# A change to a kernel

A Trainium2 kernel in raw Bass. Each change is traced through the code before it is run; then its result is given, and at the end why.

## The inputs

The reference program's inputs, by name, type and shape:

~~~text
L0_attn_x: float32 [1, 2048, 512]
L0_attn_Wq: float32 [512, 512]
L0_attn_Wk: float32 [128, 512]
L0_attn_Wv: float32 [128, 512]
L0_attn_Wo: float32 [512, 512]
L0_ffn_router_w: float32 [512, 64]
L0_ffn_router_bias: float32 [64]
L0_ffn_wg: float32 [64, 512, 128]
L0_ffn_wu: float32 [64, 512, 128]
L0_ffn_wd: float32 [64, 128, 512]
L0_ffn_swg: float32 [2, 512, 512]
L0_ffn_swu: float32 [2, 512, 512]
L0_ffn_swd: float32 [2, 512, 512]
L0_c: float32 [1, 512]
L0_wmod: float32 [512, 3072]
~~~

## The kernel

This version passes the check below. Parts that the changes do not touch are left out, as marked.

~~~python
from contextlib import ExitStack
import concourse.bass as bass
from concourse import mybir
F32 = mybir.dt.float32
BF16 = mybir.dt.bfloat16
I32 = mybir.dt.int32
U32 = mybir.dt.uint32
ALU = mybir.AluOpType
ACT = mybir.ActivationFunctionType
AX = mybir.AxisListType
P = 128
T, C = 2048, 512
NT = T // P
KC = C // P
HS, NH, NKV = 32, 16, 4
HPG = NH // NKV
SINK = 4
WT = 3
E, F, TOPK = 64, 128, 4
SH, HC = 2, 4
MAXT = 128
SLOTS = MAXT * P
# ... lines 23 to 28 stand in the diff
class Chain:
    def __init__(self, eng, sem, base=0):
        self.eng, self.sem, self.base, self.n = eng, sem, base, 0
    def step(self, ins):
        ins.then_inc(self.sem, 1)
        self.n += 1
    def last(self):
        self.eng.wait_ge(self.sem, self.base + self.n)
def wait(eng, sem, value):
    if not (isinstance(value, int) and value <= 0):
        eng.wait_ge(sem, value)
def hold(eng, g):
    eng.sem_inc(g["s_held"][eng.engine.name], 1)
def rsqrt(dve, ch, out, var, tmp):
# ... lines 43 to 48 left out
    for _ in range(3):
# ... lines 50 to 59 left out
def build_kernel(nc, x, Wq, Wk, Wv, Wo, router_w, router_bias, wg, wu, wd, swg, swu, swd, cvec, wmod, out):
    stack = ExitStack()
    with stack:
        def sb(name, shape, dt=F32, ctx=stack):
            return ctx.enter_context(nc.sbuf_tensor(name, shape, dt))
        def ps(name, shape, dt=F32, ctx=stack):
            return ctx.enter_context(nc.psum_tensor(name, shape, dt))
        def sem(name):
            return stack.enter_context(nc.semaphore(name))
        x_t = x.rearrange("b (t p) c -> p (b t) c", p=P)
# ... lines 70 to 72 left out
        slot_x = nc.dram_tensor("slot_x", [SLOTS + AHEAD_SLOTS, C], F32, kind="Internal").ap()
        slot_y = nc.dram_tensor("slot_y", [SLOTS, C], F32, kind="Internal").ap()
        X = sb("X", [P, NT, C])
        ident = sb("ident", [P, P])
        ones = sb("ones", [P, P])
        ga_row = sb("ga_row", [P, C])
        gb_row = sb("gb_row", [P, C])
        cb1_row = sb("cb1_row", [P, C])
        sb_row = sb("sb_row", [P, C])
        LG = sb("LG", [P, NT, E])
        EIDX = sb("EIDX", [P, NT, 8])
        GATE = sb("GATE", [P, NT, TOPK])
        POSI = sb("POSI", [P, NT, TOPK], I32)
        tile_expert = nc.dram_tensor("tile_expert", [1, P], I32, kind="Internal").ap()
        eid_row = sb("eid_row", [1, P], I32)
        end_row = sb("end_row", [1, E], I32)
        pairs = sb("pairs", [1, 1], I32)
        s_tile_expert = sem("s_tile_expert")
        s_held = {"DVE": sem("s_held_dve"), "Pool": sem("s_held_pool")}
# ... lines 92 to 97 stand in the diff
            A = lambda name, shape, dt=F32: sb(name, shape, dt, attn)
            WoT = A("WoT", [P, KC, C])
            V = A("V", [P, NT, P])
            Q4 = A("Q4", [P, NH, T], BF16)
# ... lines 102 to 107 stand in the diff
                attention(nc, mid, sb, ps, sem, locals())
        with ExitStack() as tail:
            dispatch(nc, tail, sb, ps, sem, locals())
        with ExitStack() as tail:
            shared_experts(nc, tail, sb, ps, sem, locals())
        with ExitStack() as tail:
            routed_experts(nc, tail, sb, ps, sem, locals())
        with ExitStack() as tail:
# ... lines 116 to 379 stand in the diff
    rt = B("rt2", [P, 2])
    v8 = B("v8", [P, 8])
    i8 = B("i8", [P, 8], U32)
    lgb = B("lgb", [P, E])
    psS = [ps(f"psS{i}", [P, C], F32, ctx) for i in range(2)]
    psT = [ps(f"psTa{i}", [P, C], F32, ctx) for i in range(2)]
    psO = ps("psO", [P, C], F32, ctx)
    psA = ps("psA", [P, C], F32, ctx)
    psX = ps("psX", [P, C], F32, ctx)
    psL = ps("psL", [P, E], F32, ctx)
    (s_mask, s_vs, s_vcur, s_scores, s_masked, s_exp, s_turned, s_copied_a, s_copied_d, s_sinkw, s_sinkt, s_sinkc,
     s_rb, s_pv, s_yu, s_y, s_part, s_proj, s_res, s_x1, s_st, s_xh, s_scaled, s_h2, s_h2w, s_h2t, s_h2c, s_h2tw,
# ... lines 392 to 400 left out
    def ahead(qt, n, by):
        qt, n = qt + (n + by) // NH, (n + by) % NH
        return None if isinstance(qt, int) and qt >= NT else (qt, n)
    def sweep(eng, slot):
        for qt in range(WT):
            for n in range(NH):
                slot(qt, n)
        with eng.Fori(WT, NT - 1) as qt:
            for n in range(NH):
                slot(qt, n)
        for qt in range(NT - 1, NT + 2):
            for n in range(NH):
# ... lines 413 to 426 stand in the diff
                sp.dma_start(g["h2t_cols"][bass.ds(i, 1)].rearrange("a p k n -> p (a k) n"), h2t[:]).then_inc(s_h2tw, 16)
            sp.wait_ge(s_h2w, 16 * NT)
# ... lines 429 to 434 stand in the diff
            def keep(m, lo, n, base, step, mult):
                pool.affine_select(out=mask[:, m, lo:lo + n], in_=mask[:, m, lo:lo + n], compare_op=ALU.is_ge,
                                   fill=-NEG, base=base, pattern=[[step, n]], channel_multiplier=mult).then_inc(s_mask, 1)
            keep(0, 0, P, 0, -1, 1)
# ... lines 439 to 445 left out
            def slot(qt, n):
                j, u = n % HPG, n // HPG
                if n == 2 and tile_in(qt, 0):
# ... lines 449 to 451 left out
                    pool.tensor_copy(Vc[:, 0:w], V[:, bass.ds(qt - (w - 1), w)]).then_inc(s_vcur, 1)
                if j == 3 and tile_in(qt, 0) and shape_of(qt)[3]:
                    G, i = qt * U + u, (qt - SINK_FROM) * U + u
                    wait(pool, s_exp, (G + 1) * HPG)
# ... lines 456 to 458 left out
                    pool.tensor_copy(skP[:, u % 2].rearrange("p (j s) -> p j s", j=HPG),
                                     S[:, b:b + HPG, KW:SW]).then_inc(s_sinkw, 1)
                if n == 8 and tile_in(qt, 1):
                    Xr = X[:, bass.ds(qt - 1, 1)].rearrange("p a c -> p (a c)")
                    wait(pool, s_res, qt)
                    pool.tensor_tensor(Xr, Xr, t1[:], ALU.add).then_inc(s_x1, 1)
                if n == 15 and tile_in(qt, 1):
                    wait(pool, s_xh, qt)
                    pool.tensor_tensor(xh[:], xh[:], g["cb1_row"][:], ALU.mult).then_inc(s_scaled, 1)
# ... lines 468 to 470 left out
                    pool.tensor_tensor(h2[:], xh[:], g["sb_row"][:], ALU.add).then_inc(s_h2, 1)
            sweep(pool, slot)
        @block.tensor
        def _(pe):
# ... lines 475 to 483 left out
            def turn(qt, n):
                wait(pe, s_exp, qt * NH + n + 1)
                wait(pe, (s_copied_a, s_copied_d)[n % 2], qt * (NH // 2) + n // 2)
                for k in range(shape_of(qt)[0] // P):
                    ins = pe.transpose(psT[n % 2][:, k * P:(k + 1) * P], S[:, n % 8, k * P:(k + 1) * P], ident[:])
                ins.then_inc(s_turned, 1)
            def sinks_turn(qt, u):
                if shape_of(qt)[3]:
                    wait(pe, s_sinkw, (qt - SINK_FROM) * U + u + 1)
                    wait(pe, s_y, qt * U + u)
                    pe.transpose(psO[0:HPG * SINK, 2 * P:3 * P], skP[:, u % 2], ident[:]).then_inc(s_sinkt, 1)
            def products(qt, u):
# ... lines 496 to 506 left out
                if sinks:
                    if isinstance(qt, int) and qt == SINK_FROM and u == 0:
                        wait(pe, s_vs, 1 + 16 * HPG)
                    pe.matmul(psO[:, 0:P], Vs[:, u, :], skT[:], start=True, stop=False, skip_group_check=True)
                for k in range(W // P):
                    for j in range(HPG):
                        ins = pe.matmul(psO[j * HS:(j + 1) * HS, 0:P], Vc[:, k, u * HS:(u + 1) * HS],
                                        PT[:, u % 2, j, k * P:(k + 1) * P], start=(k == 0 and not sinks),
                                        stop=(k == W // P - 1), skip_group_check=True)
                ins.then_inc(s_pv, 1)
            def project(qt, u):
                wait(pe, s_y, qt * U + u + 1)
                if u == 0:
                    wait(pe, s_res, qt)
                ins = pe.matmul(psA[:], yT[:, u, :], WoT[:, u, :], start=(u == 0), stop=(u == U - 1))
                ins.then_inc(s_part, 1)
            def slot(qt, n):
# ... lines 524 to 529 stand in the diff
                if j == 0 and tile_in(qt, back):
                    sinks_turn(qt - back, v)
                if j == 1 and tile_in(qt, back):
# ... lines 533 to 536 left out
                if n == 2 and tile_in(qt, 2):
                    wait(pe, s_h2, qt - 1)
                    wait(pe, s_h2c, qt - 2)
                    for k in range(KC):
                        ins = pe.transpose(psX[:, k * P:(k + 1) * P], h2[:, k::KC], ident[:])
                    ins.then_inc(s_h2t, 1)
                if n == 7 and tile_in(qt, 2):
                    wait(pe, s_h2c, qt - 1)
                    wait(pe, s_lgread, qt - 2)
# ... lines 546 to 551 stand in the diff
        @block.scalar
        def _(act):
            def exps(qt, n):
                W, k0, m, sinks = shape_of(qt)
                wait(act, s_masked, qt * NH + n + 1)
                wait(act, s_rb, qt * U + n // HPG - 1)
                w = SW if sinks else W
                act.activation(S[:, n % 8, 0:w], S[:, n % 8, 0:w], ACT.Exp, bias=nm[:, n % 8:n % 8 + 1], scale=-1.0,
                               accum_out=den[:, n % 8:n % 8 + 1]).then_inc(s_exp, 1)
            def copy(qt, n):
                W = shape_of(qt)[0]
                wait(act, s_turned, qt * NH + n + 1)
                wait(act, s_pv, qt * U + n // HPG - 1)
                act.activation(PT[:, (n // HPG) % 2, n % HPG, 0:W], psT[0][:, 0:W], ACT.Copy).then_inc(s_copied_a, 1)
            def slot(qt, n):
# ... lines 567 to 572 left out
                if j == 2 and tile_in(qt, back):
# ... lines 574 to 576 left out
                    act.activation(yU[:, v % 2, :], psO[:, 0:P], ACT.Copy).then_inc(s_yu, 1)
                if n == 4 and tile_in(qt, 2):
# ... lines 579 to 581 left out
                    act.activation(h2t[:].rearrange("p k n -> p (k n)"), psX[:], ACT.Copy).then_inc(s_h2c, 1)
# ... lines 583 to 586 left out
        def _(dve):
# ... lines 588 to 604 left out
            def step(ins):
                ins.then_inc(s_st, 1)
# ... lines 607 to 646 left out
                    dve.tensor_tensor(lgb[:], lg, g["rbias"][:], ALU.add).then_inc(s_top, 1)
# ... lines 648 to 689 left out
                    dve.tensor_tensor(t1[:], psA[:], g["ga_row"][:], ALU.mult).then_inc(s_res, 1)
# ... lines 691 to 699 left out
def dispatch(nc, ctx, sb, ps, sem, g):
    LG, EIDX, GATE, POSI = (g[k] for k in ("LG", "EIDX", "GATE", "POSI"))
    B = lambda name, shape, dt=F32: sb(name, shape, dt, ctx)
# ... lines 703 to 706 left out
    before = B("before", [P, P])
# ... lines 708 to 715 left out
    base = B("base", [P, E])
# ... lines 717 to 725 left out
    psC = ps("psC", [P, E], F32, ctx)
    s_iota, s_bef, s_cnt, s_rank, s_d, s_lk, s_ek, s_eid, s_slots = (
        sem("d_" + n) for n in ("iota", "bef", "cnt", "rank", "d", "lk", "ek", "eid", "slots"))
    s_row = [sem(f"d_row{i}") for i in range(2)]
    s_sent = [sem(f"d_sent{i}") for i in range(2)]
    with nc.Block() as block:
        @block.gpsimd
        def _(pool):
            pool.iota(iota_i[:], pattern=[[1, E]], base=0, channel_multiplier=0).then_inc(s_iota, 1)
            pool.iota(iota_pi[:], pattern=[[0, 1]], base=0, channel_multiplier=1).then_inc(s_iota, 1)
            pool.memset(before[:], 1.0).then_inc(s_bef, 1)
# ... lines 737 to 742 stand in the diff
                pool.wait_ge(s_row[b], 16 * (t // 2 + 1))
                for k in range(TOPK):
                    pool.indirect_dma_start(out=g["slot_x"], out_offset=bass.IndirectOffsetOnAxis(ap=POSI[:, t, k:k + 1], axis=0),
# ... lines 746 to 748 left out
        @block.sync
        def _(sp):
            for t in range(NT):
                b = t % 2
                if t >= 2:
                    sp.wait_ge(s_sent[b], 16 * TOPK * (t // 2))
                sp.dma_start(HR[:, b, :], g["h2_rows"][t]).then_inc(s_row[b], 16)
        @block.scalar
        def _(act):
            act.wait_ge(s_lk, 1)
            act.activation(lk[:], lk[:], ACT.Exp).then_inc(s_ek, 1)
            act.wait_ge(s_eid, 1)
            act.dma_start(g["tile_expert"].rearrange("a p -> p a"), eid_i[:]).then_inc(g["s_tile_expert"], 16)
            act.wait_ge(g["s_tile_expert"], 16)
            act.dma_start(g["eid_row"][:], g["tile_expert"]).then_inc(g["s_tile_expert"], 16)
            act.wait_ge(g["s_tile_expert"], 32)
        @block.tensor
        def _(pe):
            pe.wait_ge(s_cnt, 1)
            pe.wait_ge(s_bef, 2)
            pe.matmul(psC[:], g["ones"][:], MP[:, NT, :], start=True, stop=True).then_inc(s_rank, 1)
            for h in range(2):
                t = slice(h * NT // 2, (h + 1) * NT // 2)
                pe.matmul(psR[h][:], before[:], M[:, t, :], start=True, stop=False)
                pe.matmul(psR[h][:], g["ones"][:], MP[:, t, :], start=False, stop=True).then_inc(s_rank, 1)
        @block.vector
        def _(dve):
# ... lines 776 to 841 left out
def shared_experts(nc, ctx, sb, ps, sem, g):
    X = g["X"]
    B = lambda name, shape, dt=F32: sb(name, shape, dt, ctx)
    GT = 4
# ... lines 846 to 860 left out
    with nc.Block() as block:
        @block.sync
        def _(sp):
            sp.dma_start(WG[:], g["swg"].rearrange("s (p k) h -> p s k h", k=KC)).then_inc(s_w[0], 16)
            sp.dma_start(WU[:], g["swu"].rearrange("s (p k) h -> p s k h", k=KC)).then_inc(s_w[1], 16)
            sp.dma_start(WD[:], g["swd"].rearrange("s (c p) n -> p s c n", p=P)).then_inc(s_w[2], 16)
            for n in range(NG):
                if n >= 2:
                    sp.wait_ge(s_up, NCH * (n - 1))
                for t in range(GT):
                    sp.dma_start(HT[:, n % 2, t], g["h2t_cols"][n * GT + t]).then_inc(s_ht[n % 2], 16)
        @block.tensor
        def _(pe):
# ... lines 874 to 900 left out
        def _(act):
            for i in range(NG * NCH):
                act.wait_ge(s_gate, i + 1)
                if i >= 2:
                    act.wait_ge(s_hid, i - 1)
                act.activation(sg[:, i % 2], psG[i % 2][:], ACT.Silu).then_inc(s_silu, 1)
        @block.vector
        def _(dve):
# ... lines 909 to 921 left out
                    dve.tensor_tensor(tmp[:, i % 2], psY[i % 2][:], g["gb_row"][:], ALU.mult).then_inc(s_add, 1)
        @block.gpsimd
        def _(pool):
            for i in range(NT):
                pool.wait_ge(s_add, i + 1)
                pool.tensor_tensor(X[:, i], X[:, i], tmp[:, i % 2], ALU.add).then_inc(s_t, 1)
def routed_experts(nc, ctx, sb, ps, sem, g):
    B = lambda name, shape, dt=F32: sb(name, shape, dt, ctx)
    RING = 8
    ident = g["ident"]
# ... lines 932 to 937 left out
    hT = B("rhT", [P, 2, P])
# ... lines 939 to 948 left out
    s_wready, s_tr, s_xt, s_gu, s_silu, s_h, s_ht, s_hc, s_down, s_y = (
# ... lines 950 to 953 left out
    def sweep(eng, step, drain):
# ... lines 955 to 968 left out
    with nc.Block() as block:
        @block.gpsimd
        def _(pool):
# ... lines 972 to 1000 left out
        def _(sp):
# ... lines 1002 to 1007 left out
            def step(h, b):
                t = h * 2 + b
                load(t + 2, b)
                if not (isinstance(h, int) and h == 0):
                    store(t - 2, b)
# ... lines 1013 to 1027 left out
        def _(pe):
            def expert(t):
                return pe.value_load(g["eid_row"][0:1, bass.ds(t, 1)], min_val=0, max_val=E - 1)
            def rows(h, t, b):
                pe.wait_ge(s_x[b], 16 * (h + 1))
                wait(pe, s_xt, t - 1)
                for k in range(KC):
                    ins = pe.transpose(psX[b][:, k * P:(k + 1) * P], XT[:, b, k::KC], ident[:])
                ins.then_inc(s_tr, 1)
# ... lines 1037 to 1054 left out
            def step(h, b):
                t = h * 2 + b
                e1 = None if isinstance(h, int) and t == 0 else expert(t - 1)
                e2 = None if isinstance(h, int) and h == 0 else expert(t - 2)
                rows(h, t, b)
                if e2 is not None:
                    hidden(t - 2, b)
                if e1 is not None:
                    gate_up(t - 1, 1 - b, e1)
                if e2 is not None:
                    down(t - 2, b, e2)
# ... lines 1066 to 1075 left out
        def _(act):
            def rows(t, b):
                act.wait_ge(s_tr, t + 1)
                wait(act, s_gu, t - 1)
                act.activation(xT[:, b].rearrange("p k n -> p (k n)"), psX[b][:], ACT.Copy).then_inc(s_xt, 1)
# ... lines 1081 to 1084 left out
            def step(h, b):
                t = h * 2 + b
                rows(t, b)
                if not (isinstance(h, int) and t == 0):
                    silu(t - 1, 1 - b)
# ... lines 1090 to 1093 left out
        def _(dve):
            def mult(t, b):
# ... lines 1096 to 1105 left out
                dve.tensor_tensor(Y[:, b], psY[b][:], g["gb_row"][:], ALU.mult).then_inc(s_y, 1)
            def step(h, b):
                t = h * 2 + b
                if not (isinstance(h, int) and h == 0):
                    hidden(t - 2, b)
                if not (isinstance(h, int) and t == 0):
                    mult(t - 1, 1 - b)
                if not (isinstance(h, int) and h == 0):
                    output(h, t - 2, b)
# ... lines 1115 to 1122 left out
def combine(nc, ctx, sb, ps, sem, g):
    X, GATE, POSI = (g[k] for k in ("X", "GATE", "POSI"))
    B = lambda name, shape, dt=F32: sb(name, shape, dt, ctx)
# ... lines 1126 to 1128 left out
    s_c, s_sum, s_out = (sem("c_" + n) for n in ("c", "sum", "out"))
    with nc.Block() as block:
        @block.gpsimd
        def _(pool):
            for t in range(NT):
                b = t % NB
                wait(pool, s_sum, t - NB + 1)
                for k in range(TOPK):
                    pool.indirect_dma_start(out=YR[:, b, k, :], out_offset=None, in_=g["slot_y"],
                                            in_offset=bass.IndirectOffsetOnAxis(ap=POSI[:, t, k:k + 1], axis=0)).then_inc(s_rows[b], 16)
        @block.vector
        def _(dve):
# ... lines 1141 to 1153 left out
        def _(sp):
            for t in range(NT):
                sp.wait_ge(s_sum, t + 1)
                sp.dma_start(g["out_t"][:, t], X[:, t]).then_inc(s_out, 16)
            sp.wait_ge(s_out, 16 * NT)
# ... lines 1159 to 1172 left out
    for i, (shape, dtype) in enumerate(_OUTS):
# ... lines 1174 to 1179 left out
~~~

## The check

Each version is built for the chip and then run in the instruction-level simulator with its race detector on. The run must end, and the outputs must be finite and agree with the reference within bounds. A version can fail by a data race, a semaphore race, a deadlock, NaN or inf, wrong values, a read of memory that it has not written, or a refusal by the build. The simulator fills memory that was never written with NaN and refuses most reads of bytes that still belong to an earlier tile. The race detector takes semaphore waits and drains, with what follows from them, as order. Queue order serves between TensorE's matmuls and transposes, except in the row-tile case below; on another engine it does not order a compute instruction's write after an earlier compute instruction's read, whatever the distance. It also counts as data races, when nothing orders them, two engines on one PSUM bank and 32-partition quadrant, reads included; two matmuls from different row tiles of one tiling mode into one bank and quadrant; and two Pool instructions in which different Q7 cores both read or both write the same 16 partitions, the cores being counted from each operand's start partition. A wait on an engine's compute instruction covers its earlier compute instructions. Most reads of SBUF or PSUM bytes last written under another tensor's name are refused, padding included.

## Change 1, to the kernel above

~~~diff
--- before.py
+++ after.py
@@ -23,6 +23,8 @@
 AHEAD_SLOTS = 2 * P
 EPS = 1e-5
 NEG = -1e30
+GROUPS = 4
+GT = T // GROUPS
 SCALE = HS ** -0.5
 KW = WT * P
 SW = KW + SINK
@@ -92,6 +94,7 @@
         s_ident = sem("s_ident")
         s_in = [sem(f"s_in{i}") for i in range(10)]
         s_zero = sem("s_zero")
+        s_stacked = [sem(f"s_stacked{i}") for i in range(GROUPS)]
         s_slots_zeroed = sem("s_slots_zeroed")
         attn = ExitStack()
         with attn:
@@ -102,6 +105,8 @@
             K4 = A("K4", [P, NKV, T], BF16)
             rw = A("rw", [P, KC, E])
             rbias = A("rbias", [P, E])
+            QT = A("QT", [P, GROUPS, 2, NKV, GT], BF16)
+            KT = A("KT", [P, GROUPS, 2, GT], BF16)
             with ExitStack() as pro:
                 prologue(nc, pro, sb, ps, sem, locals())
             with ExitStack() as mid:
@@ -116,264 +121,278 @@
             combine(nc, tail, sb, ps, sem, locals())
 def prologue(nc, ctx, sb, ps, sem, g):
     X, V, Q4, K4, WoT = (g[k] for k in ("X", "V", "Q4", "K4", "WoT"))
+    QT, KT = g["QT"], g["KT"]
     ident, ones = g["ident"], g["ones"]
     s_in = g["s_in"]
     B = lambda name, shape, dt=F32: sb(name, shape, dt, ctx)
-    QT = B("QT", [P, 2, NKV, T], BF16)
-    KT = B("KT", [P, 2, T], BF16)
-    room = Q4[:].rearrange("p h t -> p (h t)").bitcast(F32)
-    WqT = room[:, 11264:13312].rearrange("p (k o) -> p k o", k=KC)
-    WkvT = room[:, 13312:14336].rearrange("p (s k o) -> p s k o", s=2, k=KC)
+    WqT = B("WqT", [P, KC, C])
+    WkvT = B("WkvT", [P, 2, KC, P])
+    xh = B("xh", [P, 2, C])
+    hT = B("hT", [P, 2, KC, P])
     cT = B("cT", [P, KC])
     sc = B("sc", [P, KC])
-    scb = room[:, 14336:14848].rearrange("p (k m) -> p k m", k=KC)
     sa_col = B("sa_col", [P, KC])
     ca1_col = B("ca1_col", [P, KC])
-    gtmp = room[:, 14848:15872].rearrange("p (s c) -> p s c", s=2)
     stats = B("stats", [P, NT, 6])
     mv = B("mv", [P, NT, 2])
     rstd = B("rstd", [P, NT])
     rt = B("rt", [P, 2, NT])
-    xh = room[:, 0:1024].rearrange("p (s c) -> p s c", s=2)
-    hT = room[:, 1024:2048].rearrange("p (s k n) -> p s k n", s=2, k=KC)
-    s_c, s_sc, s_scb, s_mod, s_modc, s_wt, s_wtc, s_dve = (
-        sem(n) for n in ("s_c", "s_sc", "s_scb", "s_mod", "s_modc", "s_wt", "s_wtc", "s_pdve"))
+    room = Q4[:].rearrange("p h t -> p (h t)").bitcast(F32)
+    wm = room[:, 0:6 * KC * C].rearrange("p (r k s n) -> p r k s n", r=3, k=KC, s=2)
+    Wqo = room[:, 6 * KC * C:8 * KC * C].rearrange("p (s o c) -> p s o c", s=2, o=KC)
+    room = K4[:].rearrange("p h t -> p (h t)").bitcast(F32)
+    Wkv = room[:, 0:2 * C].rearrange("p (s c) -> p s c", s=2)
+    scb = room[:, 2 * C:3 * C].rearrange("p (k m) -> p k m", k=KC)
+    gtmp = room[:, 3 * C:5 * C].rearrange("p (s c) -> p s c", s=2)
+    s_c, s_sc, s_scb, s_mod, s_modc, s_wt, s_wtc, s_dve, s_xh, s_tr, s_hT, s_q, s_k, s_v, s_hi, s_lo, s_vc, s_ln = (
+        sem("p_" + n) for n in ("c", "sc", "scb", "mod", "modc", "wt", "wtc", "dve", "xh", "tr", "hT", "q", "k", "v",
+                                "hi", "lo", "vc", "ln"))
+    s_wm = [sem(f"p_wm{i}") for i in range(3)]
+    psT = [ps(f"psT{i}", [P, KC, P], F32, ctx) for i in range(2)]
+    psQ = [ps(f"psQ{i}", [P, KC, P], F32, ctx) for i in range(2)]
+    psK = [ps(f"psK{i}", [P, C], F32, ctx) for i in range(2)]
+    psV = [ps(f"psV{i}", [P, C], F32, ctx) for i in range(2)]
+    psW = psT + psQ
     wmod_v = g["wmod"].rearrange("(p k) n -> p k n", k=KC)
-    SECT = 6
-    with ExitStack() as w:
-        wm = room[:, 0:4096].rearrange("p (k s n) -> p k s n", k=KC, s=2)
-        Wqo = room[:, 4096:8192].rearrange("p (s o c) -> p s o c", s=2, o=KC)
-        Wkv = room[:, 8192:9216].rearrange("p (s c) -> p s c", s=2)
-        zeros = room[:, 9216:11264]
-        psW = [ps(f"psW{i}", [P, C], F32, w) for i in range(8)]
-        s_wm = [sem(f"s_wm{i}") for i in range(3)]
-        with nc.Block() as block:
-            @block.sync
-            def _(sp):
-                sp.dma_start(cT[:], g["cvec"].rearrange("b (p k) -> (b p) k", k=KC)).then_inc(s_c, 16)
-                sp.dma_start(wm, wmod_v[:, :, 0:2 * C].rearrange("p k (s n) -> p k s n", s=2)).then_inc(s_wm[0], 16)
-                sp.dma_start(Wqo[:, 0], g["Wq"].rearrange("(o p) c -> p o c", p=P)).then_inc(s_in[0], 16)
-                sp.dma_start(Wkv[:, 0], g["Wk"]).then_inc(s_in[1], 16)
-                sp.dma_start(Wkv[:, 1], g["Wv"]).then_inc(s_in[2], 16)
-                for i in range(4):
-                    sp.dma_start(X[:, 4 * i:4 * i + 4], g["x_t"][:, 4 * i:4 * i + 4]).then_inc(s_in[3 + i], 16)
-                sp.dma_start(Wqo[:, 1], g["Wo"].rearrange("(o p) c -> p o c", p=P)).then_inc(s_in[7], 16)
-                sp.dma_start(g["rw"][:], g["router_w"].rearrange("(p k) e -> p k e", k=KC)).then_inc(s_in[8], 16)
-                sp.dma_start(g["rbias"][:], g["router_bias"].rearrange("(a e) -> a e", a=1).broadcast_to([P, E])).then_inc(s_in[9], 16)
-                for r in range(1, 3):
-                    sp.wait_ge(s_mod, 2 * r)
-                    sp.dma_start(wm, wmod_v[:, :, 2 * r * C:(2 * r + 2) * C].rearrange("p k (s n) -> p k s n", s=2)).then_inc(s_wm[r], 16)
-            @block.gpsimd
-            def _(pool):
-                pool.memset(ident[:], 0.0).then_inc(g["s_ident"], 1)
-                pool.memset(ones[:], 1.0).then_inc(g["s_ident"], 1)
-                pool.wait_ge(g["s_ident"], 2)
-                pool.affine_select(out=ident[:], in_=ident[:], compare_op=ALU.not_equal, fill=1.0, base=0,
-                                   pattern=[[-1, P]], channel_multiplier=1).then_inc(g["s_ident"], 1)
-                pool.memset(zeros, 0.0).then_inc(g["s_zero"], 1)
-                pool.wait_ge(g["s_zero"], 1)
-                slots = g["slot_x"].rearrange("(n p r) c -> n p (r c)", p=P, r=2)
-                for n in range((SLOTS + AHEAD_SLOTS) // (2 * P)):
-                    pool.dma_start(slots[n], zeros[:, 0:2 * C]).then_inc(g["s_slots_zeroed"], 16)
-                pool.wait_ge(g["s_slots_zeroed"], 16 * ((SLOTS + AHEAD_SLOTS) // (2 * P)))
-            @block.scalar
-            def _(act):
-                act.wait_ge(s_c, 16)
-                act.activation(sc[:], cT[:], ACT.Silu).then_inc(s_sc, 1)
-                for n in range(10):
-                    act.wait_ge(s_wt, n + 1)
-                    if n < 4:
-                        dst = WqT[:, n]
-                    elif n < 6:
-                        dst = WkvT[:, n - 4].rearrange("p k o -> p (k o)")
-                    else:
-                        dst = WoT[:, n - 6]
-                    act.activation(dst, psW[n % 4][:], ACT.Copy).then_inc(s_wtc, 1)
-            @block.vector
-            def _(dve):
-                ch = Chain(dve, s_dve)
-                dve.wait_ge(s_sc, 1)
+    TURNS, MODS = 2 * KC + 2, 6
+    XQ = NT // 4
+    def parts(dst, h, b, part):
+        tok = bass.ds(h % (XQ // 2) * (2 * P) + b * P, P)
+        if dst is KT:
+            return dst[:, bass.ds(h // (XQ // 2), 1), part, tok].rearrange("p a n -> p (a n)")
+        return dst[:, bass.ds(h // (XQ // 2), 1), part, :, tok].rearrange("p a g n -> p (a g) n")
+    def sweep(eng, tile):
+        for i in range(2):
+            tile(0, i, i)
+        with eng.Fori(1, NT // 2 - 1) as h:
+            for b in range(2):
+                tile(h, h * 2 + b, b)
+        for i in range(NT - 2, NT):
+            tile(NT // 2 - 1, i, i % 2)
+    with nc.Block() as block:
+        @block.sync
+        def _(sp):
+            def mod_sections(r):
+                sp.dma_start(wm[:, r], wmod_v[:, :, 2 * r * C:(2 * r + 2) * C].rearrange("p k (s n) -> p k s n", s=2)).then_inc(s_wm[r], 16)
+            sp.dma_start(cT[:], g["cvec"].rearrange("b (p k) -> (b p) k", k=KC)).then_inc(s_c, 16)
+            sp.dma_start(Wqo[:, 0], g["Wq"].rearrange("(o p) c -> p o c", p=P)).then_inc(s_in[0], 16)
+            sp.dma_start(Wkv[:, 0], g["Wk"]).then_inc(s_in[1], 16)
+            sp.dma_start(Wkv[:, 1], g["Wv"]).then_inc(s_in[2], 16)
+            for i in range(4):
+                sp.dma_start(X[:, XQ * i:XQ * (i + 1)], g["x_t"][:, XQ * i:XQ * (i + 1)]).then_inc(s_in[3 + i], 16)
+                if i == 0:
+                    mod_sections(0)
+            mod_sections(1)
+            mod_sections(2)
+            sp.dma_start(Wqo[:, 1], g["Wo"].rearrange("(o p) c -> p o c", p=P)).then_inc(s_in[7], 16)
+            sp.dma_start(g["rw"][:], g["router_w"].rearrange("(p k) e -> p k e", k=KC)).then_inc(s_in[8], 16)
+            sp.dma_start(g["rbias"][:], g["router_bias"].rearrange("(a e) -> a e", a=1).broadcast_to([P, E])).then_inc(s_in[9], 16)
+            sp.wait_ge(s_wtc, TURNS)
+            sp.wait_ge(s_modc, MODS)
+            for q in range(GROUPS - 1):
+                sp.wait_ge(s_lo, 2 * XQ * (q + 1))
+                stack_group(sp, g, q)
+            for q in range(GROUPS - 1):
+                sp.wait_ge(g["s_stacked"][q], 16 * 2 * 4 * HPG)
+        @block.gpsimd
+        def _(pool):
+            pool.memset(ident[:], 0.0).then_inc(g["s_ident"], 1)
+            pool.memset(ones[:], 1.0).then_inc(g["s_ident"], 1)
+            pool.wait_ge(g["s_ident"], 2)
+            pool.affine_select(out=ident[:], in_=ident[:], compare_op=ALU.not_equal, fill=1.0, base=0,
+                               pattern=[[-1, P]], channel_multiplier=1).then_inc(g["s_ident"], 1)
+        @block.scalar
+        def _(act):
+            act.wait_ge(s_c, 16)
+            act.activation(sc[:], cT[:], ACT.Silu).then_inc(s_sc, 1)
+            for n in range(TURNS):
+                act.wait_ge(s_wt, n + 1)
+                if n < KC:
+                    dst = WqT[:, n]
+                elif n < KC + 2:
+                    dst = WkvT[:, n - KC].rearrange("p k o -> p (k o)")
+                else:
+                    dst = WoT[:, n - KC - 2]
+                act.activation(dst, psW[n % 4][:].rearrange("p k n -> p (k n)"), ACT.Copy).then_inc(s_wtc, 1)
+            def modulated(i, b):
+                act.wait_ge(s_tr, i + 1)
+                wait(act, s_v, i - 1)
+                if isinstance(i, int) and i == 0:
+                    act.wait_ge(s_modc, 2)
                 for k in range(KC):
-                    dve.tensor_copy(scb[:, k, :], sc[:, k:k + 1].broadcast_to([P, P])).then_inc(s_scb, 1)
-                dve.wait_ge(s_mod, 1)
-                dve.tensor_copy(sa_col[:], psW[4][:, 0:KC]).then_inc(s_modc, 1)
-                dve.wait_ge(s_mod, 2)
-                dve.tensor_scalar(ca1_col[:], psW[5][:, 0:KC], 1.0, None, ALU.add).then_inc(s_modc, 1)
-                def floored(dst, src, sem_value):
-                    dve.wait_ge(s_mod, sem_value)
-                    ch.step(dve.tensor_scalar(gtmp[:, 0], src, -1.0, 0.25, ALU.mult, ALU.max))
-                    ch.last()
-                    ch.step(dve.scalar_tensor_tensor(out=gtmp[:, 0], in0=src, scalar=0.25, in1=gtmp[:, 0],
-                                                     op0=ALU.max, op1=ALU.max))
-                    ch.step(dve.tensor_scalar(gtmp[:, 1], src, 0.0, 2.0, ALU.is_ge, ALU.mult))
-                    ch.last()
-                    dve.scalar_tensor_tensor(out=dst, in0=gtmp[:, 1], scalar=-1.0, in1=gtmp[:, 0],
-                                             op0=ALU.add, op1=ALU.mult).then_inc(s_modc, 1)
-                floored(g["ga_row"][:], psW[6][:], 3)
-                dve.wait_ge(s_mod, 4)
-                dve.tensor_copy(g["sb_row"][:], psW[7][:]).then_inc(s_modc, 1)
-                dve.wait_ge(s_mod, 5)
-                dve.tensor_scalar(g["cb1_row"][:], psW[4][:], 1.0, None, ALU.add).then_inc(s_modc, 1)
-                dve.wait_ge(s_modc, 3)
-                floored(g["gb_row"][:], psW[5][:], 6)
-            @block.tensor
-            def _(pe):
-                def columns(s, bank):
-                    for c in range(KC):
-                        for k in range(KC):
-                            ins = pe.matmul(bank[:, c:c + 1], wm[:, k, s, c::KC], sc[:, k:k + 1],
-                                            start=(k == 0), stop=(k == KC - 1))
-                    ins.then_inc(s_mod, 1)
-                def rows(s, bank):
+                    ins = act.activation(hT[:, b, k, :], psT[b][:, k, :], ACT.Identity,
+                                         bias=sa_col[:, k:k + 1], scale=ca1_col[:, k:k + 1])
+                ins.then_inc(s_hT, 1)
+            def tile(h, i, b):
+                q_hi, k_hi = parts(QT, h, b, 0), parts(KT, h, b, 0)
+                if not isinstance(i, int) or i + 1 < NT:
+                    modulated(i + 1, 1 - b)
+                act.wait_ge(s_q, i + 1)
+                act.activation(q_hi, psQ[b][:], ACT.Copy, scale=-SCALE).then_inc(s_hi, 1)
+                act.wait_ge(s_k, i + 1)
+                act.activation(k_hi, psK[b][:, 0:P], ACT.Copy).then_inc(s_hi, 1)
+                act.wait_ge(s_v, i + 1)
+                act.activation(V[:, bass.ds(i, 1)].rearrange("p a c -> p (a c)"), psV[b][:, 0:P],
+                               ACT.Copy).then_inc(s_vc, 1)
+            modulated(0, 0)
+            sweep(act, tile)
+        @block.vector
+        def _(dve):
+            ch = Chain(dve, s_dve)
+            dve.wait_ge(s_sc, 1)
+            for k in range(KC):
+                dve.tensor_copy(scb[:, k, :], sc[:, k:k + 1].broadcast_to([P, P])).then_inc(s_scb, 1)
+            ln = Chain(dve, s_ln)
+            for i in range(NT):
+                if i % XQ == 0:
+                    dve.wait_ge(s_in[3 + i // XQ], 16)
+                ln.step(dve.bn_stats(stats[:, i], X[:, i]))
+                if i == XQ - 1:
+                    dve.wait_ge(s_mod, 1)
+                    dve.tensor_copy(sa_col[:], psK[0][:, 0:KC]).then_inc(s_modc, 1)
+                    dve.wait_ge(s_mod, 2)
+                    dve.tensor_scalar(ca1_col[:], psK[1][:, 0:KC], 1.0, None, ALU.add).then_inc(s_modc, 1)
+            ln.last()
+            for i in range(NT):
+                ln.step(dve.bn_aggr(mv[:, i], stats[:, i]))
+            ln.last()
+            rsqrt(dve, ln, rstd[:], mv[:, :, 1:2].rearrange("p t a -> p (t a)"), (rt[:, 0], rt[:, 1]))
+            def norm(i, b):
+                wait(dve, s_tr, i - 1)
+                dve.tensor_scalar(xh[:, b], X[:, bass.ds(i, 1)].rearrange("p a c -> p (a c)"),
+                                  mv[:, bass.ds(i, 1), 0:1].rearrange("p a b -> p (a b)"), rstd[:, bass.ds(i, 1)],
+                                  ALU.subtract, ALU.mult).then_inc(s_xh, 1)
+            def tile(h, i, b):
+                if not isinstance(i, int) or i + 2 < NT:
+                    norm(i + 2, b)
+                dve.wait_ge(s_hi, 2 * i + 1)
+                dve.scalar_tensor_tensor(out=parts(QT, h, b, 1), in0=psQ[b][:], scalar=-SCALE, in1=parts(QT, h, b, 0),
+                                         op0=ALU.mult, op1=ALU.subtract).then_inc(s_lo, 1)
+                dve.wait_ge(s_hi, 2 * i + 2)
+                dve.scalar_tensor_tensor(out=parts(KT, h, b, 1), in0=psK[b][:, 0:P], scalar=1.0, in1=parts(KT, h, b, 0),
+                                         op0=ALU.mult, op1=ALU.subtract).then_inc(s_lo, 1)
+            def floored(dst, src, sem_value):
+                dve.wait_ge(s_mod, sem_value)
+                ch.step(dve.tensor_scalar(gtmp[:, 0], src, -1.0, 0.25, ALU.mult, ALU.max))
+                ch.last()
+                ch.step(dve.scalar_tensor_tensor(out=gtmp[:, 0], in0=src, scalar=0.25, in1=gtmp[:, 0],
+                                                 op0=ALU.max, op1=ALU.max))
+                ch.step(dve.tensor_scalar(gtmp[:, 1], src, 0.0, 2.0, ALU.is_ge, ALU.mult))
+                ch.last()
+                dve.scalar_tensor_tensor(out=dst, in0=gtmp[:, 1], scalar=-1.0, in1=gtmp[:, 0],
+                                         op0=ALU.add, op1=ALU.mult).then_inc(s_modc, 1)
+            norm(0, 0)
+            norm(1, 1)
+            floored(g["ga_row"][:], psV[0][:], 3)
+            dve.wait_ge(s_mod, 4)
+            dve.tensor_copy(g["sb_row"][:], psV[1][:]).then_inc(s_modc, 1)
+            dve.wait_ge(s_mod, 5)
+            dve.tensor_scalar(g["cb1_row"][:], psK[0][:], 1.0, None, ALU.add).then_inc(s_modc, 1)
+            dve.wait_ge(s_modc, 3)
+            floored(g["gb_row"][:], psK[1][:], 6)
+            sweep(dve, tile)
+        @block.tensor
+        def _(pe):
+            def columns(s, bank):
+                for c in range(KC):
                     for k in range(KC):
-                        ins = pe.matmul(bank[:], scb[:, k, :], wm[:, k, s, :], start=(k == 0), stop=(k == KC - 1))
-                    ins.then_inc(s_mod, 1)
-                def turn(n, blocks):
-                    if n >= 4:
-                        pe.wait_ge(s_wtc, n - 3)
-                    for j, b in enumerate(blocks):
-                        ins = pe.transpose(psW[n % 4][:, j * P:(j + 1) * P], b, ident[:])
-                    ins.then_inc(s_wt, 1)
-                pe.wait_ge(s_sc, 1)
-                pe.wait_ge(s_wm[0], 16)
-                columns(0, psW[4])
-                columns(1, psW[5])
-                pe.wait_ge(g["s_ident"], 3)
-                pe.wait_ge(s_in[0], 16)
+                        ins = pe.matmul(bank[:, c:c + 1], wm[:, 0, k, s, c::KC], sc[:, k:k + 1],
+                                        start=(k == 0), stop=(k == KC - 1))
+                ins.then_inc(s_mod, 1)
+            def rows(r, s, bank):
                 for k in range(KC):
-                    turn(k, [Wqo[:, 0, o, k::KC] for o in range(KC)])
-                pe.wait_ge(s_in[1], 16)
-                turn(4, [Wkv[:, 0, k::KC] for k in range(KC)])
-                pe.wait_ge(s_in[2], 16)
-                turn(5, [Wkv[:, 1, k::KC] for k in range(KC)])
-                pe.wait_ge(s_in[7], 16)
+                    ins = pe.matmul(bank[:], scb[:, k, :], wm[:, r, k, s, :], start=(k == 0), stop=(k == KC - 1))
+                ins.then_inc(s_mod, 1)
+            def turn(n, blocks):
+                if n >= 4:
+                    pe.wait_ge(s_wtc, n - 3)
+                for j, b in enumerate(blocks):
+                    ins = pe.transpose(psW[n % 4][:, j, :], b, ident[:])
+                ins.then_inc(s_wt, 1)
+            pe.wait_ge(g["s_ident"], 3)
+            pe.wait_ge(s_in[0], 16)
+            for k in range(KC):
+                turn(k, [Wqo[:, 0, o, k::KC] for o in range(KC)])
+            pe.wait_ge(s_in[1], 16)
+            turn(KC, [Wkv[:, 0, k::KC] for k in range(KC)])
+            pe.wait_ge(s_in[2], 16)
+            turn(KC + 1, [Wkv[:, 1, k::KC] for k in range(KC)])
+            pe.wait_ge(s_sc, 1)
+            pe.wait_ge(s_wm[0], 16)
+            columns(0, psK[0])
+            columns(1, psK[1])
+            pe.wait_ge(s_scb, KC)
+            pe.wait_ge(s_wm[1], 16)
+            rows(1, 0, psV[0])
+            rows(1, 1, psV[1])
+            pe.wait_ge(s_wm[2], 16)
+            pe.wait_ge(s_modc, 2)
+            rows(2, 0, psK[0])
+            rows(2, 1, psK[1])
+            pe.wait_ge(s_in[7], 16)
+            for k in range(KC):
+                turn(KC + 2 + k, [Wqo[:, 1, o, k * P:(k + 1) * P] for o in range(KC)])
+            def turned(i, b):
+                pe.wait_ge(s_xh, i + 1)
+                wait(pe, s_hT, i - 1)
                 for k in range(KC):
-                    turn(6 + k, [Wqo[:, 1, o, k * P:(k + 1) * P] for o in range(KC)])
-                pe.wait_ge(s_scb, KC)
-                pe.wait_ge(s_wm[1], 16)
-                rows(0, psW[6])
-                rows(1, psW[7])
-                pe.wait_ge(s_wm[2], 16)
-                pe.wait_ge(s_modc, 2)
-                rows(0, psW[4])
-                rows(1, psW[5])
-    with ExitStack() as w:
-        psT = [ps(f"psT{i}", [P, KC, P], F32, w) for i in range(2)]
-        psQ = [ps(f"psQ{i}", [P, KC, P], F32, w) for i in range(2)]
-        psK = [ps(f"psK{i}", [P, C], F32, w) for i in range(2)]
-        psV = [ps(f"psV{i}", [P, C], F32, w) for i in range(2)]
-        s_xh, s_tr, s_hT, s_q, s_k, s_v, s_hi, s_lo, s_vc, s_ln, s_rep = (
-            sem(n) for n in ("s_xh", "s_tr", "s_hT", "s_q", "s_k", "s_v", "s_hi", "s_lo", "s_vc", "s_ln", "s_rep"))
-        with nc.Block() as block:
-            @block.vector
-            def _(dve):
-                def norm(i, b):
-                    dve.tensor_scalar(xh[:, b], X[:, bass.ds(i, 1)].rearrange("p a c -> p (a c)"),
-                                      mv[:, bass.ds(i, 1), 0:1].rearrange("p a b -> p (a b)"), rstd[:, bass.ds(i, 1)],
-                                      ALU.subtract, ALU.mult).then_inc(s_xh, 1)
-                def low_parts(i, b):
-                    tok = bass.ds(i * P, P)
-                    dve.wait_ge(s_hi, 2 * i + 1)
-                    dve.scalar_tensor_tensor(out=QT[:, 1, :, tok], in0=psQ[b][:], scalar=-SCALE, in1=QT[:, 0, :, tok],
-                                             op0=ALU.mult, op1=ALU.subtract).then_inc(s_lo, 1)
-                    dve.wait_ge(s_hi, 2 * i + 2)
-                    dve.scalar_tensor_tensor(out=KT[:, 1, tok], in0=psK[b][:, 0:P], scalar=1.0, in1=KT[:, 0, tok],
-                                             op0=ALU.mult, op1=ALU.subtract).then_inc(s_lo, 1)
-                for i in range(4):
-                    dve.wait_ge(s_in[3 + i], 16)
-                ch = Chain(dve, s_ln)
-                for i in range(NT):
-                    ch.step(dve.bn_stats(stats[:, i], X[:, i]))
-                ch.last()
-                for i in range(NT):
-                    ch.step(dve.bn_aggr(mv[:, i], stats[:, i]))
-                ch.last()
-                rsqrt(dve, ch, rstd[:], mv[:, :, 1:2].rearrange("p t a -> p (t a)"), (rt[:, 0], rt[:, 1]))
-                with dve.Fori(0, NT // 2) as h:
-                    for b in range(2):
-                        i = h * 2 + b
-                        dve.wait_ge(s_tr, (i + 0))
-                        norm(i, b)
-                        low_parts(i, b)
-            @block.tensor
-            def _(pe):
-                with pe.Fori(0, NT // 2) as h:
-                    for b in range(2):
-                        i = h * 2 + b
-                        pe.wait_ge(s_xh, i + 1)
-                        for k in range(KC):
-                            ins = pe.transpose(psT[b][:, k, :], xh[:, b, k::KC], ident[:])
-                        ins.then_inc(s_tr, 1)
-                        pe.wait_ge(s_hT, i + 1)
-                        pe.wait_ge(s_lo, i * 2)
-                        for o in range(KC):
-                            for k in range(KC):
-                                ins = pe.matmul(psQ[b][:, o, :], WqT[:, k, o * P:(o + 1) * P], hT[:, b, k, :],
-                                                start=(k == 0), stop=(k == KC - 1))
-                        ins.then_inc(s_q, 1)
-                        for k in range(KC):
-                            ins = pe.matmul(psK[b][:, 0:P], WkvT[:, 0, k, :], hT[:, b, k, :],
-                                            start=(k == 0), stop=(k == KC - 1))
-                        ins.then_inc(s_k, 1)
-                        pe.wait_ge(s_vc, i + 0)
-                        for k in range(KC):
-                            ins = pe.matmul(psV[b][:, 0:P], hT[:, b, k, :], WkvT[:, 1, k, :],
-                                            start=(k == 0), stop=(k == KC - 1))
-                        ins.then_inc(s_v, 1)
-            @block.scalar
-            def _(act):
-                with act.Fori(0, NT // 2) as h:
-                    for b in range(2):
-                        i = h * 2 + b
-                        tok = bass.ds(i * P, P)
-                        act.wait_ge(s_tr, i + 1)
-                        act.wait_ge(s_v, i + 0)
-                        for k in range(KC):
-                            ins = act.activation(hT[:, b, k, :], psT[b][:, k, :], ACT.Identity,
-                                                 bias=sa_col[:, k:k + 1], scale=ca1_col[:, k:k + 1])
-                        ins.then_inc(s_hT, 1)
-                        act.wait_ge(s_q, i + 1)
-                        act.activation(QT[:, 0, :, tok], psQ[b][:], ACT.Copy, scale=-SCALE).then_inc(s_hi, 1)
-                        act.wait_ge(s_k, i + 1)
-                        act.activation(KT[:, 0, tok], psK[b][:, 0:P], ACT.Copy).then_inc(s_hi, 1)
-                        act.wait_ge(s_v, i + 1)
-                        act.activation(V[:, bass.ds(i, 1)].rearrange("p a c -> p (a c)"), psV[b][:, 0:P],
-                                       ACT.Copy).then_inc(s_vc, 1)
-            @block.sync
-            def _(sp):
-                sp.wait_ge(s_lo, 2 * NT)
-                sp.wait_ge(s_v, NT)
-                n = 0
-                for j in range(HPG):
-                    for r in range(4):
-                        sp.dma_start(Q4[r * HS:(r + 1) * HS, j::HPG, :], QT[j * HS:(j + 1) * HS, r // 2, :, :]).then_inc(s_rep, 16)
-                        sp.dma_start(K4[r * HS:(r + 1) * HS, j, :], KT[j * HS:(j + 1) * HS, r % 2, :]).then_inc(s_rep, 16)
-                        n += 32
-                sp.wait_ge(s_rep, n)
+                    ins = pe.transpose(psT[b][:, k, :], xh[:, b, k::KC], ident[:])
+                ins.then_inc(s_tr, 1)
+            def tile(h, i, b):
+                if not isinstance(i, int) or i + 1 < NT:
+                    turned(i + 1, 1 - b)
+                pe.wait_ge(s_hT, i + 1)
+                wait(pe, s_lo, (i - 1) * 2)
+                for o in range(KC):
+                    for k in range(KC):
+                        ins = pe.matmul(psQ[b][:, o, :], WqT[:, k, o * P:(o + 1) * P], hT[:, b, k, :],
+                                        start=(k == 0), stop=(k == KC - 1))
+                ins.then_inc(s_q, 1)
+                if isinstance(i, int) and i == 0:
+                    pe.wait_ge(s_modc, MODS)
+                for k in range(KC):
+                    ins = pe.matmul(psK[b][:, 0:P], WkvT[:, 0, k, :], hT[:, b, k, :],
+                                    start=(k == 0), stop=(k == KC - 1))
+                ins.then_inc(s_k, 1)
+                wait(pe, s_vc, i - 1)
+                for k in range(KC):
+                    ins = pe.matmul(psV[b][:, 0:P], hT[:, b, k, :], WkvT[:, 1, k, :],
+                                    start=(k == 0), stop=(k == KC - 1))
+                ins.then_inc(s_v, 1)
+            pe.wait_ge(s_wtc, TURNS)
+            turned(0, 0)
+            sweep(pe, tile)
+def stack_group(sp, g, q):
+    tok = slice(q * T // GROUPS, (q + 1) * T // GROUPS)
+    for j in range(HPG):
+        for r in range(4):
+            rows, dst = slice(j * HS, (j + 1) * HS), slice(r * HS, (r + 1) * HS)
+            sp.dma_start(g["Q4"][dst, j::HPG, tok], g["QT"][rows, q, r // 2]).then_inc(g["s_stacked"][q], 16)
+            sp.dma_start(g["K4"][dst, j, tok], g["KT"][rows, q, r % 2]).then_inc(g["s_stacked"][q], 16)
 def attention(nc, ctx, sb, ps, sem, g):
     X, V, Q4, K4, WoT = (g[k] for k in ("X", "V", "Q4", "K4", "WoT"))
     ident, LG = g["ident"], g["LG"]
     B = lambda name, shape, dt=F32: sb(name, shape, dt, ctx)
     S_AHEAD, M_AHEAD, E_AHEAD = 3, 2, 1
     U = NKV
+    GROUP_DMAS = 2 * 4 * HPG
     mask = B("mask", [P, 4, SW], BF16)
+    room = g["QT"][:].rearrange("p q r h n -> p (q r h n)").bitcast(F32)
     S = B("S", [P, 8, SW])
     den = B("den", [P, 8])
     nm = B("nm", [P, 8])
-    PT = B("PT", [P, 2, HPG, KW])
+    PT = room[:, 0:2 * HPG * KW].rearrange("p (s j n) -> p s j n", s=2, j=HPG)
+    yT, t1, xh, h2, h2t = (room[:, 2 * HPG * KW + i * C:2 * HPG * KW + (i + 1) * C] for i in range(5))
+    yT, h2t = yT.rearrange("p (u n) -> p u n", u=NKV), h2t.rearrange("p (k n) -> p k n", k=KC)
     skP = B("skP", [P, 2, HPG * SINK])
     skT = B("skT", [HPG * SINK, P])
     Vs = B("Vs", [HPG * SINK, NKV, P])
     Vc = B("Vc", [P, WT, P])
     RB = B("RB", [P, 2, HPG, HS])
+    zeros = g["KT"][:].rearrange("p q r n -> p (q r n)").bitcast(F32)[:, 0:2 * C]
     rden = B("rden", [P, 2, HPG])
     s_rden = sem("a_rden")
     yU = B("yU", [P, 2, P])
-    yT = B("yT", [P, NKV, P])
-    t1 = B("t1", [P, C])
-    xh = B("xh2", [P, C])
-    h2 = B("h2", [P, C])
-    h2t = B("h2t", [P, KC, P])
     stats = B("stats2", [P, 6])
     mv = B("mv2", [P, 2])
     rstd = B("rstd2", [P, 1])
@@ -413,14 +432,23 @@
                 slot(qt, n)
     def tile_in(qt, back):
         return not isinstance(qt, int) or 0 <= qt - back < NT
+    slots = g["slot_x"].rearrange("(n p r) c -> n p (r c)", p=P, r=2)
+    PIECES = SLOTS // (2 * P * NT)
+    def zero_rows(sp, i):
+        for m in range(PIECES if not isinstance(i, int) else (slots.shape[0] - PIECES * NT)):
+            sp.dma_start(slots[bass.ds(i * PIECES + m, 1)].rearrange("a p n -> (a p) n"), zeros).then_inc(g["s_slots_zeroed"], 16)
     with nc.Block() as block:
         @block.sync
         def _(sp):
+            stack_group(sp, g, GROUPS - 1)
             sp.wait_ge(s_vs, 1)
             for j in range(HPG):
                 sp.dma_start(Vs[j * SINK:(j + 1) * SINK, :, j * HS:(j + 1) * HS],
                              V[0:SINK, 0, :].rearrange("p (g d) -> p g d", g=NKV)).then_inc(s_vs, 16)
+            sp.wait_ge(g["s_zero"], 1)
+            zero_rows(sp, NT)
             with sp.Fori(0, NT) as i:
+                zero_rows(sp, i)
                 sp.wait_ge(s_h2, i + 1)
                 sp.dma_start(g["h2_rows"][bass.ds(i, 1)].rearrange("a p c -> p (a c)"), h2[:]).then_inc(s_h2w, 16)
                 sp.wait_ge(s_h2c, i + 1)
@@ -429,6 +457,7 @@
             sp.wait_ge(s_h2tw, 16 * NT)
         @block.gpsimd
         def _(pool):
+            pool.memset(zeros, 0.0).then_inc(g["s_zero"], 1)
             pool.memset(Vs[:], 0.0).then_inc(s_vs, 1)
             pool.memset(mask[:], 0.0).then_inc(s_mask, 1)
             pool.wait_ge(s_mask, 1)
@@ -524,6 +553,9 @@
                 j, u = n % HPG, n // HPG
                 if tile_in(qt, 0):
                     turn(qt, n)
+                if isinstance(qt, int) and qt == 1 and n == 0:
+                    for q in range(1, GROUPS):
+                        pe.wait_ge(g["s_stacked"][q], GROUP_DMAS * 16)
                 if h := ahead(qt, n, S_AHEAD):
                     scores(*h)
                 back, v = (0, u - 1) if u else (1, U - 1)
@@ -546,6 +578,8 @@
                     for k in range(KC):
                         ins = pe.matmul(psL[:], h2t[:, k, :], g["rw"][:, k, :], start=(k == 0), stop=(k == KC - 1))
                     ins.then_inc(s_logit, 1)
+            pe.wait_ge(g["s_stacked"][0], GROUP_DMAS * 16)
+            pe.wait_ge(g["s_in"][8], 16)
             for n in range(S_AHEAD):
                 scores(0, n)
             sweep(pe, slot)
@@ -737,6 +771,7 @@
             pool.wait_ge(s_bef, 1)
             pool.affine_select(out=before[:], in_=before[:], compare_op=ALU.is_ge, fill=0.0, base=-1,
                                pattern=[[1, P]], channel_multiplier=-1).then_inc(s_bef, 1)
+            pool.wait_ge(g["s_slots_zeroed"], 16 * ((SLOTS + AHEAD_SLOTS) // (2 * P)))
             pool.wait_ge(s_slots, 1)
             for t in range(NT):
                 b = t % 2
~~~

### Trace

1. The hunks in order.
 - Constants: GROUPS=4, GT=512.
 - s_stacked, four semaphores.
 - QT and KT become attn tensors, split into four groups.
 - Prologue: one Block replaces two. Loads are staged in Q4 and K4; WqT, WkvT, xh, hT get own space; tiles are pipelined; psW = psT + psQ; SP stacks groups 0..2.
 - Attention: PT, yT, t1, xh, h2, h2t become views of QT, and `zeros` a view of KT.
 - SP of attention stacks group 3 and zeroes slot_x; Pool memsets `zeros`; PE waits on s_stacked and s_in[8].
 - Dispatch: Pool waits on s_slots_zeroed.

2. Staging sizes. Q4 is 16*2048*2 = 65536 B = 16384 words. `wm` takes 0..12287 and Wqo 12288..16383, an exact fit. K4 is 4096 words; Wkv, scb and gtmp end at 2560. The r, k, s, n split of wm is 3*4*2*512 = 12288, which agrees.

3. SBUF bytes per partition.
 - Persistent: X 32768, ident and ones 1024, four rows 8192, LG 4096, EIDX 512, GATE 256, POSI 256, eid_row 512, end_row 256, pairs about 32: 47904.
 - attn: WoT 8192, V 8192, Q4 65536, K4 16384, rw 1024, rbias 256, QT 32768, KT 8192: 140544. Running sum 188448.
 - Prologue: 8192+4096+4096+4096 = 20480, small tensors about 770, giving about 209700.
 - Attention: mask 3104, S 12416, den and nm 64, skP 128, skT 512, Vs 2048, Vc 1536, RB 1024, rden 32, yU 1024, the rest about 364: 22252, giving 210700, or about 210800 with padding.
 The Trainium skill's SBUF page gives about 208 KiB usable, 212992 B. Both fit, by about 2 KiB in attention. Left-out lines could hold small tensors, but the printed B calls look like the whole list.

4. PSUM. The prologue opens psT, psQ, psK, psV, two each: eight banks. Attention opens eight after the prologue context closes. No excess.

5. Modulation order. PE: turns 0..5, columns into psK0/psK1 (s_mod 1, 2), rows into psV0/psV1 (3, 4), then `pe.wait_ge(s_modc, 2)` and rows into psK0/psK1 (5, 6). Can a row matmul meet DVE's read of psK? sa_col and ca1_col raise s_modc to 2, so both reads are done. Tile 0 writes psK only after `pe.wait_ge(s_modc, MODS)`, and psV later still on the same queue. MODS = 6 matches sa, ca1, ga, sb, cb1, gb. gtmp reuse by gb is held by `dve.wait_ge(s_modc, 3)`.

6. Is there a cycle here? DVE needs s_mod 1 after bn_stats 0..3, which need s_sc 1 and s_in[3]. PE reaches columns after six turns, drained by ACT through s_wtc. PE's turns 6..9 need s_in[7]; SP's loads have no waits in front of them. No cycle. psW reuse: turn 6 uses psQ0 after s_wtc 3, which covers turn 2.

7. Pipeline, trip i=0. PE turned(1) needs s_xh 2, from norm(1,1) before DVE's sweep. ACT modulated(0) needs s_tr 1 and s_modc 2; modulated(1) needs s_tr 2. PE then needs s_hT 1. DVE norm(2) needs s_tr 1. All are met.
 Middle trip i=6, b=0: turned(7) waits s_hT 6, so tile 5's read of psT1 is over. modulated(7) waits s_v 6, freeing hT1 from tile 5. norm(8) waits s_tr 7, freeing xh0 from tile 6. psQ0 and psK0 wait s_lo 10, the low parts of tiles 0..4. psV0 waits s_vc 5, tile 4's copy.
 Last trips: i=14 issues turned(15) and no norm(16); i=15 issues neither. Fori(1,7) covers tiles 2..13. Counts close.

8. ACT and DVE on one bank: the DVE read of psQ waits s_hi 2i+1, that of psK waits 2i+2, each after ACT's read. The next PE write waits on s_lo, which follows both. No collision.

9. parts(): h//2 picks the group and h%2*256+b*128 the token. Tile 13 (h=6, b=1) is group 3, offset 128; 13*128 = 1664 = 1536+128. Correct. Q output is [P,4,128], like psQ.

10. stack_group in the prologue. Group q waits s_lo 8(q+1): four tiles, two increments each, with the high parts implied by DVE's s_hi waits. Can it overwrite staged weights? `sp.wait_ge(s_wtc, TURNS)` (10) covers all transposes from Wqo and Wkv; `sp.wait_ge(s_modc, MODS)` covers wm and scb through s_mod, and gtmp because its last reader raises s_modc. Thirty-two DMAs give 512, equal to 16*2*4*HPG. Shapes [32,4,512] and [32,512] match.

11. Group 3 is read in attention with no wait on DVE's last low part. Does the Block boundary order it? In the passing version DVE writes sa_col in one Block and ACT reads it in the next with no semaphore chain between them, and the detector accepted that; the boundary therefore orders engine work. SP's stacking DMAs need a wait, which groups 0..2 have at the end of the prologue.

12. QT views. A group is 2048 words. PT occupies 0..3071 and the five others 3072..5631, inside groups 0..2 (to 6143). Group 3 starts at 6144, so its stacking DMAs never meet the new writes. KT groups are 512 words: `zeros` is 0..1023, groups 0 and 1, and group 3 starts at 1536. Names stay QT and KT, so no foreign-name read arises.

13. PE in attention. Groups 1..3 are awaited at qt=1, n=0, before scores(1,3). Earlier scores touch at most tiles 0 and 1, inside group 0 (tiles 0..3), awaited first. SP issues group 3 before any wait, so no cycle. The new s_in[8] wait covers rw; rbias's wait, if any, stands in left-out DVE lines.

14. Slot zeroing. slots has 16640/256 = 65 pieces, PIECES = 4. zero_rows(NT) writes piece 64; the loop writes 0..63. 65*16 = 1040 equals the dispatch wait, which precedes the scatters. SP reads `zeros` after s_zero 1.

15. SP leaves attention without waiting on s_slots_zeroed. Can dispatch overwrite `zeros` while a DMA still reads it? KT begins near 47904+132352 = 180256 B. Dispatch's tensors start near 47904; shapes of the size of [P,NT,E] are 4 KiB, so reaching KT would take over 130 KB. Some allocations are left out, but the printed ones come nowhere near. Pool's wait in dispatch then orders the later phases.

16. Weighing. The riskiest new access is group 3's stacking beside the QT and KT views; step 12's word ranges separate them. The unwaited zero reads are separated by address, and space is tight but fits. No fault stands; residual doubt lies in left-out allocations and index arithmetic on `h`. The forecast is a pass.

Verdict before the run: it passes the check (chance of passing: 80 in 100).

### Result

The version passed the check.

## Why change 1 passed

A near version failed with a data race:

~~~text
RaceCondition: Single-core race (core 0)
WRITE(QT) without proper synchronization with prior op READ(QT) that updates s_stacked1 to 112, but this WRITE only waited on s_stacked1 >= 0. The prior op is SDMA packets on HWDGE queue of SP (qSPDynamicHW) engines 0,1,2,3,4,5,6,7,8,9,10,11,12,13,14,15 (#52 on engine 0).
Prior Instruction I-108 :  SP DMACopy out=[dt.bfloat16@Q4_set+3146240:[[32768, 32], [8192, 4], [1, 512]]] in=[dt.bfloat16@QT_set+6144:[[16384, 32], [512, 4], [1, 512]]] queue=qSPDynamicHW mode=Copy oob_is_err=True cce_op=AluOpType.bypass single_packet=False ant_dge_precooked=False  update:S[s_stacked1]+=16
[cut]
~~~

From that version to this one (the hunks that bear on the fault; 3 others are left out):

~~~diff
--- before.py
+++ after.py
@@ -193,4 +193,6 @@
                 sp.wait_ge(s_lo, 2 * XQ * (q + 1))
                 stack_group(sp, g, q)
+            for q in range(GROUPS - 1):
+                sp.wait_ge(g["s_stacked"][q], 16 * 2 * 4 * HPG)
         @block.gpsimd
         def _(pool):
@@ -377,8 +379,10 @@
     mask = B("mask", [P, 4, SW], BF16)
     room = g["QT"][:].rearrange("p q r h n -> p (q r h n)").bitcast(F32)
-    S = room[:, 0:8 * SW].rearrange("p (h n) -> p h n", h=8)
+    S = B("S", [P, 8, SW])
     den = B("den", [P, 8])
     nm = B("nm", [P, 8])
-    PT = room[:, 8 * SW:8 * SW + 2 * HPG * KW - 0].rearrange("p (s j n) -> p s j n", s=2, j=HPG)
+    PT = room[:, 0:2 * HPG * KW].rearrange("p (s j n) -> p s j n", s=2, j=HPG)
+    yT, t1, xh, h2, h2t = (room[:, 2 * HPG * KW + i * C:2 * HPG * KW + (i + 1) * C] for i in range(5))
+    yT, h2t = yT.rearrange("p (u n) -> p u n", u=NKV), h2t.rearrange("p (k n) -> p k n", k=KC)
     skP = B("skP", [P, 2, HPG * SINK])
     skT = B("skT", [HPG * SINK, P])
~~~

Attention now writes `PT`, `yT`, `t1`, `xh`, `h2` and `h2t` into `QT`, the source of the stacking DMAs. A group is 2048 fp32 words. `PT` takes 0..3071 and the other five 3072..5631, all inside groups 0..2. Group 3, still being copied during attention, starts at 6144.

Groups 0..2 are safe because the prologue's SP ends with `sp.wait_ge(g["s_stacked"][q], 16 * 2 * 4 * HPG)`: all 32 DMAs per group, 512 increments. A wait on `s_lo` shows only that the source is ready, not that its reading is over.

The near version lacked that wait. Its message names a read at `QT_set+6144`: group 1, low part, words 3072..4095, the seventh DMA (112). Its `S` covered 0..3103 and its `PT` 3104..6175, so both overlapped that read. The message is cut before the writer; it is likely one of these two. PE's group 1 wait at `qt == 1` comes too late to hold back qt 0 writes. That `PT` also entered group 3 by 32 words (its outcome there not run); the new layout removes this.

The message points to the deciding rule: the write must be synchronized with the prior read, here through a wait on the read's semaphore. The Trainium skill agrees that only the full count means a DMA is done.

On a chip. No chip run of this version is shown, and a pass in the simulator leaves that open.

The trace in hindsight. Steps 11 and 12 decided it together: the end-of-prologue waits for groups 0..2, and word ranges that stop before 6144. Step 16 ranks group 3 as riskiest; the near run failed on group 1, which step 11 had closed.

Step 11 is false in "with no semaphore chain between them". PE waits `pe.wait_ge(s_modc, 2)`, later increments `s_tr`, and ACT waits on `s_tr` before reading `sa_col`. The pass itself now supports what that argument was for: group 3's read after DVE's last low part is accepted, though SP waits on `s_lo` only up to 24.

Step 15 rested on left-out allocations and step 3 on the printed ones being complete; the pass settles fit and that reuse for this checker only.

To carry over. When scratch views are laid over a buffer that DMAs still read, check in words which pieces the views cover, and that every DMA reading those pieces is awaited to its full count before the first new write.
